# A change to a kernel

A Trainium2 kernel in raw Bass. Each change is traced through the code before it is run; then its result is given, and at the end why.

## The inputs

From the reference program:

~~~python
kernel_name = 'mk_seq_postln_d1_jaxref_r8_22b9d2'
_drawn_inputs = setup_inputs
def setup_inputs(seed: int=0):
    np.random.seed(seed)
    _w = jnp.asarray
    def _L0_attn_setup():
        import jax, jax.numpy as jnp
        import numpy as np
        B, S, E, H = (8, 128, 128, 16)
        EPS = 0.001
        key = jax.random.key(seed)
        ks = jax.random.split(key, 5)
        x = jax.random.normal(ks[0], (B, S, E), dtype=jnp.float32)
        Wq = jax.random.normal(ks[1], (E, E), dtype=jnp.float32) * 0.02
        Wk = jax.random.normal(ks[2], (E, E), dtype=jnp.float32) * 0.02
        Wv = jax.random.normal(ks[3], (E, E), dtype=jnp.float32) * 0.02
        rel_table = jax.random.normal(ks[4], (2 * S - 1, H), dtype=jnp.float32) * 0.02
        gamma = jnp.ones((E,), dtype=jnp.float32)
        beta = jnp.zeros((E,), dtype=jnp.float32)
        return {'x': x, 'Wq': Wq, 'Wk': Wk, 'Wv': Wv, 'rel_table': rel_table, 'gamma': gamma, 'beta': beta}
    _L0_attn_in = _L0_attn_setup()
    def _L0_ffn_setup():
        import jax, jax.numpy as jnp
        import numpy as np
        TOP_K = 4
        key = jax.random.key(seed)
        ks = jax.random.split(key, 5)
        B, T, D = (2, 128, 128)
        P, PD = (32, 32)
        return {'x': jax.random.normal(ks[0], (B, T, D), dtype=jnp.float32), 'hasher_w': jax.random.normal(ks[1], (PD, D), dtype=jnp.float32) * 0.03, 'keys': jax.random.normal(ks[2], (P, PD), dtype=jnp.float32) * 0.1, 'values_down': jax.random.normal(ks[3], (P, D, PD), dtype=jnp.float32) * 0.01, 'values_up': jax.random.normal(ks[4], (P, PD, D), dtype=jnp.float32) * 0.01, 'scale': jnp.full((1,), 0.1, dtype=jnp.float32)}
    _L0_ffn_in = _L0_ffn_setup()
    _d = {'L0_attn_x': _L0_attn_in['x'], 'L0_attn_Wq': _L0_attn_in['Wq'], 'L0_attn_Wk': _L0_attn_in['Wk'], 'L0_attn_Wv': _L0_attn_in['Wv'], 'L0_attn_rel_table': _L0_attn_in['rel_table'], 'L0_attn_gamma': _L0_attn_in['gamma'], 'L0_attn_beta': _L0_attn_in['beta'], 'L0_ffn_hasher_w': _L0_ffn_in['hasher_w'], 'L0_ffn_keys': _L0_ffn_in['keys'], 'L0_ffn_values_down': _L0_ffn_in['values_down'], 'L0_ffn_values_up': _L0_ffn_in['values_up'], 'L0_ffn_scale': _L0_ffn_in['scale']}
    _x0 = _d['L0_attn_x']
    _d['L0_attn_x'] = jax.random.normal(jax.random.fold_in(jax.random.key(seed), 1), (4, 512, 128), dtype=_x0.dtype)
    del _x0
    return _d
def setup_inputs(seed=0):
    import zlib
    import numpy as np
    out = dict(_drawn_inputs(seed))
    spreads = {'L0_attn_gamma': (1.0, 0.2), 'L0_attn_beta': (0.0, 0.1)}
    factors = {'L0_attn_Wq': 8.0,
     'L0_attn_Wk': 8.0,
     'L0_ffn_hasher_w': 42.005,
     'L0_ffn_keys': 41.407,
     'L0_ffn_values_down': 44.173,
     'L0_ffn_values_up': 40.714}
    for name, (base, spread) in spreads.items():
        noise = np.random.default_rng([zlib.crc32(name.encode()), seed]).standard_normal(out[name].shape)
        drawn = base * np.exp(spread * noise) if base else spread * noise
        out[name] = jnp.asarray(drawn.astype(out[name].dtype))
    for name, factor in factors.items():
        out[name] = (out[name] * factor).astype(out[name].dtype)
    return out
~~~

## The kernel

This version passes the check below. Parts that the changes do not touch are left out, as marked.

~~~python
import concourse.bass as bass
from concourse import mybir
from contextlib import ExitStack
def bass_postln_attention_product_key_ffn(nc, x, w_q, w_k, w_v, rel_table, gamma, beta,
                                          hasher_w, keys, values_down, values_up, ffn_scale, out):
    F32, BF16 = mybir.dt.float32, mybir.dt.bfloat16
    ALU, ACT, AX = mybir.AluOpType, mybir.ActivationFunctionType, mybir.AxisListType
    B, S, E = x.shape
    H = rel_table.shape[1]
    D = E // H
    P = 128
    C = S // P
    J = 4
    G = H // J
    U = G * C
    NE, PD = keys.shape
    NJ = P // PD
    FJ = NE // NJ
    TOPK = 4
    PARTS = 3
# ... lines 21 to 27 stand in the diff
    TILE = 32
    EPS_ATTENTION, EPS_LN = 1e-3, 1e-5
    def constant_from(h):
        return min(max(-(-(LAST - S + HPB + HPB * h) // HPB), 0), H)
    CG = sum(constant_from((g + 1) * J - 1) == 0 for g in range(G))
# ... lines 33 to 36 left out
    with ctx:
        def sb(name, shape, dt=F32):
            return ctx.enter_context(nc.sbuf_tensor(name, shape, dt))
        def pb(name, shape, dt=F32):
            return ctx.enter_context(nc.psum_tensor(name, shape, dt))
        def sem(name):
            return ctx.enter_context(nc.semaphore(name))
        ident, ident_bf = sb("ident", [P, P]), sb("ident_bf", [P, P], BF16)
        minus_half, zeros = sb("minus_half", [P, C]), sb("zeros", [P, NE])
# ... lines 46 to 68 left out
        attn = sb("attn", [P, C, E])
        bias_t = sb("bias_t", [P, 2, S])
# ... lines 71 to 76 stand in the diff
        sdiff, sexp = sb("sdiff", [P, C, NE]), sb("sexp", [P, C, NE])
        above, ties, rank = sb("above", [P, C, NE]), sb("ties", [P, C, NE]), sb("rank", [P, C, NE])
        keep, mask, wexp = sb("keep", [P, C, NE]), sb("mask", [P, C, NE]), sb("wexp", [P, C, NE])
        n_above, wsum, winv, wscale = sb("n_above", [P, C]), sb("wsum", [P, C]), sb("winv", [P, C]), sb("wscale", [P, C])
        w_tok, w_t = sb("w_tok", [P, C, NE]), sb("w_t", [P, P])
        w_rows = sb("w_rows", [P, FJ, S])
        tanh_sb = sb("tanh_sb", [P, 3, S])
        hid = sb("hid", [P, FJ, S])
        y, y_out = sb("y", [P, C, E]), sb("y_out", [P, C, E])
# ... lines 86 to 89 left out
        si_ps = pb("si_ps", [P, S])
        stack_dram = nc.dram_tensor("stack_dram", [B, 2, H, D * PARTS * PARTS, S], BF16, kind="Internal").ap()
# ... lines 92 to 105 left out
        bias_mm, bias_copied, bias_turned, bias_kept = (
            sem("bias_mm"), sem("bias_copied"), sem("bias_turned"), sem("bias_kept"))
        scores_ready, probs_ready, pv_done = sem("scores_ready"), sem("probs_ready"), sem("pv_done")
        sm_ready, max_ready = sem("sm_ready"), sem("max_ready")
        shift_chain, shift_split = sem("shift_chain"), sem("shift_split")
        v_ready, o_copied, rsum_ready = sem("v_ready"), sem("o_copied"), sem("rsum_ready")
        xb_ready = sem("xb_ready")
        misc_ready, misc_done, hidden_made = sem("misc_ready"), sem("misc_done"), sem("hidden_made")
# ... lines 114 to 159 stand in the diff
            return f * FJ + (j + 1)
        def down_bank(t, j):
            return st_ps[:, j % 3, :] if isinstance(t, int) and t == B else mi_ps[:, :]
        def score_bank(k):
            return 1 if k == U * J - 1 else k % 3
# ... lines 165 to 180 stand in the diff
            return [(st_ps[:, 0, :], st_ps[:, 1, :], st_ps[:, 2, :]), (ov_ps[:, :], mi_ps[:, :], si_ps[:, :])][b % 2]
        def bias_banks(g):
            return [(st_ps[:, 0, :], st_ps[:, 2, :]), (st_ps[:, 1, :], st_ps[:, 0, :])][(g - CG) % 2]
        def is0(t):
            return isinstance(t, int) and t == 0
# ... lines 186 to 196 stand in the diff
            def load_slice(t, g):
                if not is0(t):
                    sp.wait_ge(scores_ready, (t - 1) * (J * U) + J * C * (g + 1))
                    apart(sp)
                for a, stack in enumerate((q_stack, k_stack)):
                    src = stack_dram[t, a, g * J:(g + 1) * J]
                    sp.dma_start(stack[0:TERMS, g * J:(g + 1) * J, :], src.rearrange("h r s -> r h s")) \
                      .then_inc(stack_loaded[g], 16)
# ... lines 205 to 224 left out
            for a in range(2):
                sp.wait_ge(prep_split, 3 * a + 3)
                rows = stack_dram[0, a, 0:J].rearrange("h (d i j) s -> (h d) i j s", i=PARTS, j=PARTS)
                for n in range(PARTS):
                    dst = rows[:, :, n, :] if a == 0 else rows[:, n, :, :]
# ... lines 230 to 233 left out
            for b in range(B):
                for a in range(2):
# ... lines 236 to 238 left out
                    for n in range(PARTS):
                        dst = rows[:, :, n, :] if a == 0 else rows[:, n, :, :]
                        sp.dma_start(dst, parts[h0 * D:, b, a]).then_inc(parts_written[b], 16)
                if b == 0:
                    sp.wait_ge(parts_written[0], 2 * PARTS * 16)
                    for g in range(1, G):
                        load_slice(0, g)
                    sp.dma_start(gamma_sb[:], bass.AP(gamma.tensor, 0, [[0, P], [1, E]])).then_inc(rows_loaded, 16)
                    sp.dma_start(scale_sb[:], bass.AP(ffn_scale.tensor, 0, [[0, P], [1, 1]])).then_inc(rows_loaded, 16)
                if b == B - 2:
                    load_shift(0, 0)
            sp.dma_start(down_sb[:], values_down.rearrange("n d p -> d n p")).then_inc(experts_loaded, 16)
# ... lines 251 to 257 stand in the diff
                    load_shift(t, 1)
# ... lines 259 to 286 stand in the diff
            def split_shift(t, g):
                n, m = t * G + g, neg_max[:, g % 2, :]
                pool.wait_ge(max_ready, n * (J * C) + J * C)
                if not (is0(t) and g == 0):
                    pool.wait_ge(misc_ready, shift_job(t, g - 1, is_misc) if g else shift_job(t - 1, G - 1, is_misc))
                    apart(pool)
                nc.gpsimd.tensor_copy(shift_parts[:, 0, :], m).then_inc(shift_chain, 1)
                pool.wait_ge(shift_chain, n * 3 + 1)
                nc.gpsimd.tensor_sub(shift_res[:], m, shift_parts[:, 0, :]).then_inc(shift_chain, 1)
                pool.wait_ge(shift_chain, n * 3 + 2)
                apart(pool)
                nc.gpsimd.tensor_copy(shift_parts[:, 1, :], shift_res[:]).then_inc(shift_chain, 1)
                pool.wait_ge(shift_chain, n * 3 + 3)
                nc.gpsimd.tensor_sub(shift_parts[:, 2, :], shift_res[:], shift_parts[:, 1, :]).then_inc(shift_split, 1)
            def fetch_values(t, g):
                if not is0(t):
                    pool.wait_ge(pv_done, (t - 1) * U + C * (g + 1))
                    apart(pool)
# ... lines 305 to 321 stand in the diff
                nc.gpsimd.tensor_tensor(hid[:, j], hid[:, j], w_rows[:, j], ALU.mult).then_inc(weighed, 1)
            nc.gpsimd.memset(ident[:], 0.0).then_inc(consts_made, 1)
# ... lines 324 to 341 left out
            for b in range(B):
                pool.wait_ge(prep_mm, 4 * b + 1)
                nc.gpsimd.tensor_tensor(x_sb[:, b], x_sb[:, b], beta_sb[:].unsqueeze(1).to_broadcast([P, C, E]),
                                        ALU.add).then_inc(xb_ready, 1)
# ... lines 346 to 357 stand in the diff
                if attention:
                    split_shift(t, 1)
# ... lines 360 to 365 stand in the diff
                    nc.gpsimd.tensor_tensor(z[:], z[:], gamma_sb[:].unsqueeze(1).to_broadcast([P, C, E]),
# ... lines 367 to 373 stand in the diff
                    split_shift(t, 2)
                if experts:
                    pool.wait_ge(dve_step, dve_at(f, "top"))
                    nc.gpsimd.tensor_tensor(sdiff[:], sim[:], top[:, :, 0:1].to_broadcast([P, C, NE]),
                                            ALU.subtract).then_inc(pool_step, 1)
                if attention:
                    if more:
# ... lines 381 to 401 stand in the diff
                return nc.scalar.activation(dst, src, ACT.Copy, scale=scale)
            for b in range(B):
# ... lines 404 to 406 left out
                for a, made in enumerate((q_made, k_made)):
                    act.wait_ge(prep_mm, 4 * b + 2 + a)
                    copy(parts[:, b, a, 0, :], made).then_inc(prep_copied, 1)
# ... lines 410 to 418 left out
            def bias_copy(g):
# ... lines 420 to 424 left out
                made = bias_banks(g)[0][:, 0:n * HPB].rearrange("p (r a) -> p r a", r=n)
# ... lines 426 to 451 left out
            def exp(t, u, j):
                n = t * U + u
                act.wait_ge(scores_ready, J * n + j + 1)
                if j == 0 and not (is0(t) and u < 2):
# ... lines 456 to 467 stand in the diff
                if name == "x1t":
                    act.wait_ge(side_ready, job(t, name, is_side))
                    copy(x1_t[:], si_ps[:]).then_inc(side_done, 1)
                    return
                if name == "sim":
                    act.wait_ge(side_ready, job(t, name, is_side))
                    copy(sim[:].rearrange("p c n -> p (c n)"), si_ps[:, 0:C * NE]).then_inc(side_done, 1)
                    return
                act.wait_ge(misc_ready, job(t, name, is_misc))
                if name == "wt":
                    copy(w_t[:], mi_ps[:, 0:P]).then_inc(misc_done, 1)
# ... lines 479 to 488 stand in the diff
                                expert_copy(t, name)
                for u in range(U):
                    before, behind = JOBS.get(u, ([], []))
                    if attention:
# ... lines 493 to 501 stand in the diff
                        nc.scalar.activation(sexp[:], sdiff[:], ACT.Exp).then_inc(act_step, 1)
                    if attention:
                        exp(t, u, J - 1)
                    copies(behind)
            rounds(act, round_)
        @block.vector
        def _(dve):
# ... lines 509 to 520 left out
            def maximum(t, pos, c):
                n, g = t * U + pos, (pos // J) % G
                dve.wait_ge(sm_ready, C * n + c + 1)
                if pos % J == 0 and c == 0 and not (is0(t) and pos // J < 2):
                    dve.wait_ge(shift_split, t * G + pos // J - 1)
# ... lines 526 to 536 stand in the diff
                    dve.wait_ge(side_ready, job(in_round, name, is_side))
                else:
                    dve.wait_ge(misc_ready, job(in_round, name, is_misc))
                bank, done = (si_ps, side_done) if is_side(name) else (mi_ps, misc_done)
                o = bank[:].rearrange("p (c j w) -> p c j w", c=C, j=J)
                n = t * G + g
                nc.vector.reciprocal(rsum[:], o[:, :, :, D]).then_inc(rsum_ready, 1)
                dve.wait_ge(rsum_ready, n + 1)
# ... lines 545 to 560 stand in the diff
                i.then_inc(dve_step, 1)
            def flat(a):
                return a[:].rearrange("p c n -> p (c n)")
            def hidden(t, j):
                dve.wait_ge(act_step, act_at(t - 1, f"tanh{j}"))
                nc.vector.scalar_tensor_tensor(out=hid[:, j], in0=tanh_sb[:, j % 3, :], scalar=1.0, in1=down_bank(t, j),
                                               op0=ALU.add, op1=ALU.mult).then_inc(hidden_made, 1)
            def tail_norms(f):
                def normed(k, dst, n):
                    dve.wait_ge(pool_step, pool_at(f, k + "pow"))
                    for c in range(C):
                        i = nc.vector.tensor_scalar(dst[:, c, :], z[:, c, :], mv[:, c, 0:1], rstd[:, c:c + 1],
# ... lines 573 to 585 stand in the diff
                                        ALU.mult).then_inc(tail_made, 1)
                dve.wait_ge(tail_made, 3)
                nc.vector.tensor_tensor(z[:], z[:], x_sb[:, f], ALU.add).then_inc(tail_made, 1)
                dve.wait_ge(tail_made, 4)
                stats_of(f, "b", z)
                mv_of(f, "b")
                normed("b", x1, 5)
            def expert_steps(t, u, s, attention):
                f = t - 1
                at = (u, s)
# ... lines 596 to 646 left out
                elif at == (9, 1):
                    after(f, "winv")
                    step(nc.vector.tensor_scalar(wscale[:], winv[:], half_scale[:, 0:1], None, ALU.mult))
                    after(f, "wscale")
                    step(nc.vector.tensor_tensor(w_tok[:], wexp[:], wscale[:].unsqueeze(2).to_broadcast([P, C, NE]),
                                                 ALU.mult))
# ... lines 653 to 695 stand in the diff
            pitch = rel_t[:, :].ap[0][0]
            def prep(b):
# ... lines 698 to 734 left out
            def values(t, u):
                n, g, kc = t * U + u, u // C, u % C
                if kc == 0:
                    pe.wait_ge(v_ready, t * G + g + 1)
                    if not (is0(t) and g == 0):
                        pe.wait_ge(o_copied, t * G + g)
                pe.wait_ge(probs_ready, J * n + J)
                for j in range(J):
                    i = nc.tensor.matmul(ov_ps[j * TILE:(j + 1) * TILE, :], v_cur[:, kc, g * J + j, :],
                                         probs[:, u % 2, j, :], start=(kc == 0), stop=(kc == C - 1))
# ... lines 745 to 755 stand in the diff
                    i = nc.tensor.matmul(si_ps[:, c * P:(c + 1) * P], hid[:, j, c * P:(c + 1) * P], up_sb[:, j, :],
                                         start=(j == 0 and c == 0), stop=(j == FJ - 1), skip_group_check=True)
                if j == FJ - 1:
                    i.then_inc(side_ready, 1)
# ... lines 760 to 778 stand in the diff
                elif int(name[4:]) >= 3:
                    pe.wait_ge(hidden_made, hidden_count(f, int(name[4:]) - 3))
                if name.startswith("o"):
                    g = int(name[1:])
                    pe.wait_ge(o_copied, (f if g == G - 1 else t) * G + g + 1)
# ... lines 784 to 801 left out
                elif name == "wt":
                    pe.wait_ge(dve_step, dve_at(f, "w"))
                    i = turn(bank[:, 0:P], w_tok[:].rearrange("p c n -> p (c n)"), ident[:])
                else:
                    j = int(name[4:])
                    if j == 0:
                        pe.wait_ge(experts_loaded, 32)
# ... lines 809 to 818 stand in the diff
            early_maxima(3)
            pe.wait_ge(rel_loaded, 16)
            pe.wait_ge(prep_copied, 4 * (B - 1) + 4)
            pe.wait_ge(prep_split, 3 * (2 * (B - 2) + 1) + 1)
# ... lines 823 to 844 left out
            for g in range(CG, G):
# ... lines 846 to 848 left out
                for kc in range(C):
# ... lines 850 to 855 left out
                        i.then_inc(bias_mm, 1)
                    early_maxima(1)
# ... lines 858 to 880 stand in the diff
                    def score(*heads):
                        for j in heads:
                            if attention:
                                scores(t, u, j)
                    score(0)
                    maxima(0)
                    score(1, 2)
                    maxima(1)
                    if u and attention:
                        values(t, u - 1)
                    elif u == 0 and experts:
                        values(t - 1, U - 1)
                    maxima(2)
                    jobs(before)
                    score(3)
# ... lines 896 to 905 stand in the diff
    import numpy as np
    import concourse.bacc as bacc
# ... lines 908 to 914 left out
        args.append(nc.dram_tensor(name, a.shape, _mybir.dt.from_np(a.dtype), kind="ExternalInput").ap())
# ... lines 916 to 919 left out
~~~

## The check

Each version is built for the chip and then run in the instruction-level simulator with its race detector on. The run must end, and the outputs must be finite and agree with the reference within bounds. A version can fail by a data race, a semaphore race, a deadlock, NaN or inf, wrong values, a read of memory that it has not written, or a refusal by the build. The simulator fills memory that was never written with NaN and refuses most reads of bytes that still belong to an earlier tile.

## Change 1, to the kernel above

~~~diff
--- before.py
+++ after.py
@@ -21,7 +21,8 @@
     TERMS = PARTS * PARTS * D
     SHIFT_ROW = 96
     SCORE_SCALE = float(E) ** -0.5
-    LEAD = 8
+    LEAD = 7
+    EARLY = 22
     HPB = S // H
     LAST = rel_table.shape[0] - 1
     NWIN = S
@@ -71,6 +72,8 @@
         bias_v = sb("bias_v", [P, C, H, B, D])
         z = sb("z", [P, C, E])
         stats, mv = sb("stats", [P, C, 6]), sb("mv", [P, C, 2])
+        late_stats, late_mv = sb("late_stats", [P, C, 6]), sb("late_mv", [P, C, 2])
+        late_veps, late_rstd = sb("late_veps", [P, C]), sb("late_rstd", [P, C])
         veps, rstd = sb("veps", [P, C]), sb("rstd", [P, C])
         x1, x1_t = sb("x1", [P, C, E]), sb("x1_t", [P, S])
         sim, top = sb("sim", [P, C, NE]), sb("top", [P, C, 8])
@@ -114,46 +117,55 @@
         side_ready, side_done = sem("side_ready"), sem("side_done")
         dve_step, pool_step, act_step = sem("dve_step"), sem("pool_step"), sem("act_step")
         w_loaded = [sem(f"w_loaded{j}") for j in range(FJ)]
-        tail_made = sem("tail_made")
+        tail_made, late_step, late_pool = sem("tail_made"), sem("late_step"), sem("late_pool")
         weighed, tail_weighed = sem("weighed"), sem("tail_weighed")
         w_written, y_made, y_stored = sem("w_written"), sem("y_made"), sem("y_stored")
-        MAXIMA = [3] * 6 + [4] * 4 + [5] * 6
-        assert sum(MAXIMA) == U * C and len(MAXIMA) == U
-        def maxima_of(u, more):
-            first = LEAD * C + sum(MAXIMA[:u])
-            return [divmod(k, C) for k in range(first, first + MAXIMA[u]) if more or k < U * C]
-        JOBS = {0: ([], ["o3"]), 2: (["shift1"], []), 4: ([], ["o0"]), 5: ([], ["x1t"]),
+        MAXIMA, MAXIMA_FIRST = [C] * U, [C + 1] * (LEAD * C - EARLY) + [C] * (U - LEAD * C + EARLY)
+        def maxima_of(t, u, more):
+            counts, first = (MAXIMA_FIRST, EARLY) if is0(t) else (MAXIMA, LEAD * C)
+            first += sum(counts[:u])
+            return [divmod(k, C) for k in range(first, first + counts[u]) if more or k < U * C]
+        JOBS = {0: (["up0", "up1"], ["o3"]), 1: (["up2", "up3"], []), 2: (["shift1", "up4"], ["up5"]),
+                3: (["up6"], ["up7"]), 4: ([], ["o0"]), 5: ([], ["x1t"]),
                 6: (["sim", "shift2"], ["down0"]), 7: ([], ["down1"]), 8: ([], ["o1", "down2"]),
-                9: ([], ["wt", "down3"]), 10: (["shift3"], ["down4"]), 11: (["up0"], ["down5"]),
-                12: (["up1", "up2"], ["down6"]), 13: (["up3", "up4"], ["down7"]),
-                14: (["shift0", "up5"], ["o2", "up6", "up7"])}
+                9: (["shift3"], ["wt", "down3"]), 10: ([], ["down4"]), 11: ([], ["down5"]),
+                12: ([], ["down6"]), 13: ([], ["o2", "down7"]), 14: (["shift0"], [])}
         OWN = ("shift0", "shift1", "shift2", "shift3", "o0", "o1", "o2")
-        SIDE = ("o3", "o0", "x1t", "sim", "o1", f"up{FJ - 1}")
+        SIDE = ("o0", "x1t", "sim", "o1", f"up{FJ - 1}")
         def is_misc(n):
             return n[:2] != "up" and n not in SIDE
         def is_kept(n):
             return is_misc(n) and n[:4] != "down"
         def is_side(n):
             return n in SIDE
-        def here(n, attention, experts, more):
-            return (attention if n in OWN else experts) and (more or n != "shift0")
+        FIRST, SECOND, EVERY = (True, False, True, False), (True, True, True, False), (True, True, True, True)
+        LAST_ONE, TAIL = (True, True, False, True), (False, True, False, True)
+        def here(n, attention, experts, more, late):
+            return (late if n[:2] == "up" else attention if n in OWN else experts) and (more or n != "shift0")
+        def jobs_of(kind):
+            return [n for u in sorted(JOBS) for half in JOBS[u] for n in half if here(n, *kind)]
         def job(t, name, counted):
-            first, every, last, tail = (
-                [n for u in sorted(JOBS) for half in JOBS[u] for n in half if here(n, *kind) and (counted(n) or n == name)]
-                for kind in ((True, False, True), (True, True, True), (True, True, False), (False, True, False)))
-            own = 1 if counted(name) else 0
-            many = [len([n for n in names if counted(n)]) for names in (first, every, last)]
+            kinds = (FIRST, SECOND, EVERY, LAST_ONE, TAIL)
+            n = [len([x for x in jobs_of(kind) if counted(x)]) for kind in kinds]
+            rounds_before = {0: [0] * 5, 1: [1, 0, 0, 0, 0], B - 1: [1, 1, B - 3, 0, 0], B: [1, 1, B - 3, 1, 0],
+                             B + 1: [1, 1, B - 3, 1, 1]}
             prologue = 0 if counted is is_side else 1
-            if isinstance(t, int) and t == 0:
-                return prologue + first.index(name) + own
-            if isinstance(t, int) and t == B:
-                return prologue + many[0] + (B - 2) * many[1] + many[2] + tail.index(name) + own
-            names = last if isinstance(t, int) and t == B - 1 else every
-            return (t - 1) * many[1] + (prologue + many[0] + names.index(name) + own)
+            if isinstance(t, int):
+                before = prologue + sum(a * b for a, b in zip(n, rounds_before.get(t, [1, 1, t - 2, 0, 0])))
+                kind = {0: FIRST, 1: SECOND, B - 1: LAST_ONE, B: TAIL}.get(t, EVERY)
+            else:
+                kind = EVERY
+            if isinstance(t, int) and t == B + 1:
+                return before + 1
+            names = jobs_of(kind)
+            inside = len([x for x in names[:names.index(name)] if counted(x)]) + (1 if counted(name) else 0)
+            if isinstance(t, int):
+                return before + inside
+            return (t - 2) * n[2] + (prologue + n[0] + n[1] + inside)
         def shift_job(t, g, counted):
             if g:
                 return job(t, f"shift{g}", counted)
-            return 1 if isinstance(t, int) and t == 0 else job(t - 1, "shift0", counted)
+            return 1 if is0(t) else job(t - 1, "shift0", counted)
         TAIL_VECTOR = [j for j in range(FJ) if j % 3 != 2]
         TAIL_POOL = [j for j in range(FJ) if j % 3 == 2]
         def hidden_count(f, j):
@@ -165,16 +177,21 @@
         def scores_since(k):
             return next(n for n in range(1, 5) if score_bank((k - n) % (U * J)) == score_bank(k))
         DVE_STEPS = ["astats", "amv", "bstats", "bmv", "top", "above", "ties", "n_above", "rank", "keep", "mask",
-                     "wexp", "wsum", "winv", "wscale", "w", "cstats", "cmv"]
+                     "wexp", "wsum", "winv", "wscale", "w"]
+        LATE_STEPS = ["cstats", "cmv"]
         POOL_STEPS = ["bias", "aeps", "acentre", "apow", "ascale", "gamma", "resid", "beps", "bcentre", "bpow",
-                      "bscale", "sdiff", "ceps", "ccentre", "cpow"]
+                      "bscale", "sdiff"]
+        LATE_POOL = ["ceps", "ccentre", "cpow"]
         ACT_STEPS = ["tanh0", "sexp"] + [f"tanh{j}" for j in range(1, FJ)]
         def dve_at(f, name):
-            return f * len(DVE_STEPS) + (DVE_STEPS.index(name) + 1)
-        POOL_TAIL = ["aeps", "apow", "beps", "bpow", "sdiff", "ceps", "cpow"]
+            names = LATE_STEPS if name in LATE_STEPS else DVE_STEPS
+            return f * len(names) + (names.index(name) + 1)
+        POOL_TAIL, LATE_POOL_TAIL = ["aeps", "apow", "beps", "bpow", "sdiff"], ["ceps", "cpow"]
         def pool_at(f, name):
-            names = POOL_TAIL if isinstance(f, int) and f == B - 1 else POOL_STEPS
-            return f * len(POOL_STEPS) + (names.index(name) + 1)
+            tail = isinstance(f, int) and f == B - 1
+            if name in LATE_POOL:
+                return f * len(LATE_POOL) + ((LATE_POOL_TAIL if tail else LATE_POOL).index(name) + 1)
+            return f * len(POOL_STEPS) + ((POOL_TAIL if tail else POOL_STEPS).index(name) + 1)
         def act_at(f, name):
             return f * len(ACT_STEPS) + (ACT_STEPS.index(name) + 1)
         def prep_banks(b):
@@ -186,11 +203,12 @@
         def apart(engine):
             engine.sem_inc(waits_met, 1)
         def rounds(engine, round_):
-            round_(0, True, False, True)
-            with engine.Fori(1, B - 1) as t:
-                round_(t, True, True, True)
-            round_(B - 1, True, True, False)
-            round_(B, False, True, False)
+            round_(0, *FIRST)
+            round_(1, *SECOND)
+            with engine.Fori(2, B - 1) as t:
+                round_(t, *EVERY)
+            round_(B - 1, *LAST_ONE)
+            round_(B, *TAIL)
         block = ctx.enter_context(nc.Block())
         @block.sync
         def _(sp):
@@ -251,7 +269,7 @@
             sp.dma_start(up_sb[:], values_up.rearrange("(j n) p d -> (n p) j d", j=FJ)).then_inc(experts_loaded, 16)
             for b in range(1, B):
                 sp.wait_ge(parts_written[b], 2 * PARTS * 16)
-            def round_(t, attention, experts, more):
+            def round_(t, attention, experts, more, late):
                 if attention:
                     if not is0(t):
                         load_slice(t, G - 1)
@@ -259,28 +277,30 @@
                     if more:
                         load_slice(t + 1, 0)
                     load_shift(t, 2)
-                    if more:
-                        load_slice(t + 1, 1)
+                if late:
+                    store(t - 2)
+                if attention and more:
+                    load_slice(t + 1, 1)
                 if experts:
-                    f = t - 1
                     sp.wait_ge(misc_done, job(t, "wt", is_kept))
                     apart(sp)
                     sp.dma_start(w_dram.rearrange("n c q -> c n q"), w_t[:, :]).then_inc(w_written, 16)
                 if attention:
                     load_shift(t, 3)
                 if experts:
-                    sp.wait_ge(w_written, f * 16 + 16)
+                    sp.wait_ge(w_written, (t - 1) * 16 + 16)
                     for j in range(FJ):
                         src = bass.AP(w_dram.tensor, j * NJ * S, [[S, NJ], [0, PD], [1, S]])
                         sp.dma_start(w_rows[:, j, :], src).then_inc(w_loaded[j], 16)
                 if attention and more:
                     load_slice(t + 1, 2)
                     load_shift(t + 1, 0)
-                if experts:
-                    sp.wait_ge(y_made, t)
-                    apart(sp)
-                    sp.dma_start(out[t - 1].rearrange("(c p) e -> p c e", p=P), y_out[:]).then_inc(y_stored, 16)
+            def store(f):
+                sp.wait_ge(y_made, f + 1)
+                apart(sp)
+                sp.dma_start(out[f].rearrange("(c p) e -> p c e", p=P), y_out[:]).then_inc(y_stored, 16)
             rounds(sp, round_)
+            store(B - 1)
             sp.wait_ge(y_stored, 16 * B + 1)
         @block.gpsimd
         def _(pool):
@@ -305,17 +325,19 @@
                 nc.gpsimd.tensor_copy(v_cur[:, :, g * J:(g + 1) * J, 0:D],
                                       v_all[:, :, g * J:(g + 1) * J, t, :]).then_inc(v_ready, 1)
             def norm(f, k, eps, dst, src, centre=True):
-                pool.wait_ge(dve_step, dve_at(f, k + "mv"))
+                made, done = (late_step, late_pool) if k == "c" else (dve_step, pool_step)
+                m, v, scale = (late_mv, late_veps, late_rstd) if k == "c" else (mv, veps, rstd)
+                pool.wait_ge(made, dve_at(f, k + "mv"))
                 apart(pool)
-                nc.gpsimd.tensor_scalar(veps[:], mv[:, :, 1], eps, None, ALU.add).then_inc(pool_step, 1)
+                nc.gpsimd.tensor_scalar(v[:], m[:, :, 1], eps, None, ALU.add).then_inc(done, 1)
                 if centre:
-                    nc.gpsimd.tensor_tensor(dst, src, mv[:, :, 0:1].to_broadcast([P, C, E]), ALU.subtract) \
-                        .then_inc(pool_step, 1)
-                pool.wait_ge(pool_step, pool_at(f, k + "eps"))
-                nc.gpsimd.tensor_tensor(rstd[:], veps[:], minus_half[:], ALU.pow).then_inc(pool_step, 1)
+                    nc.gpsimd.tensor_tensor(dst, src, m[:, :, 0:1].to_broadcast([P, C, E]), ALU.subtract) \
+                        .then_inc(done, 1)
+                pool.wait_ge(done, pool_at(f, k + "eps"))
+                nc.gpsimd.tensor_tensor(scale[:], v[:], minus_half[:], ALU.pow).then_inc(done, 1)
                 if centre:
-                    pool.wait_ge(pool_step, pool_at(f, k + "pow"))
-                    return nc.gpsimd.tensor_tensor(dst, dst, rstd[:].unsqueeze(2).to_broadcast([P, C, E]), ALU.mult)
+                    pool.wait_ge(done, pool_at(f, k + "pow"))
+                    return nc.gpsimd.tensor_tensor(dst, dst, scale[:].unsqueeze(2).to_broadcast([P, C, E]), ALU.mult)
             def weigh(f, t, j):
                 pool.wait_ge(hidden_made, hidden_count(f, j))
                 pool.wait_ge(w_loaded[j], f * 16 + 16)
@@ -346,12 +368,12 @@
             for g in range(G):
                 fetch_values(0, g)
             split_shift(0, 0)
-            def round_(t, attention, experts, more):
+            def round_(t, attention, experts, more, late):
                 f = t - 1
                 if attention and not is0(t):
                     fetch_values(t, G - 1)
                 if experts and attention:
-                    pool.wait_ge(side_done, job(t, "o3", is_side))
+                    pool.wait_ge(misc_done, job(t, "o3", is_kept))
                     nc.gpsimd.tensor_tensor(z[:].rearrange("p c (h d) -> p c h d", d=D),
                                             attn[:].rearrange("p c (h d) -> p c h d", d=D),
                                             bias_v[:, :, :, f, :], ALU.add).then_inc(pool_step, 1)
@@ -360,6 +382,7 @@
                 if experts and not attention:
                     norm(f, "a", EPS_ATTENTION, None, None, centre=False)
                     norm(f, "b", EPS_LN, None, None, centre=False)
+                    late_norm(t - 2)
                 elif experts:
                     norm(f, "a", EPS_ATTENTION, z[:], z[:]).then_inc(pool_step, 1)
                     pool.wait_ge(pool_step, pool_at(f, "ascale"))
@@ -367,7 +390,11 @@
                                             ALU.mult).then_inc(pool_step, 1)
                     pool.wait_ge(pool_step, pool_at(f, "gamma"))
                     nc.gpsimd.tensor_tensor(z[:], z[:], x_sb[:, f], ALU.add).then_inc(pool_step, 1)
+                    if late:
+                        pool.wait_ge(late_step, dve_at(f - 1, "cstats"))
                     norm(f, "b", EPS_LN, x1[:], z[:]).then_inc(pool_step, 1)
+                    if late:
+                        late_norm(t - 2)
                 if attention:
                     if more:
                         fetch_values(t + 1, 0)
@@ -381,21 +408,24 @@
                         fetch_values(t + 1, 1)
                     split_shift(t, 3)
                 if experts:
-                    for j in range(FJ - 2) if attention else TAIL_POOL:
+                    for j in range(FJ // 2) if attention else TAIL_POOL:
                         weigh(f, t, j)
-                if attention and more:
-                    fetch_values(t + 1, 2)
-                if experts and attention:
-                    weigh(f, t, FJ - 2)
-                if attention and more:
-                    split_shift(t + 1, 0)
-                if experts and attention:
-                    weigh(f, t, FJ - 1)
-                    pool.wait_ge(y_stored, f * 16 + 1)
-                    norm(f, "c", EPS_LN, y_out[:], y[:]).then_inc(y_made, 1)
-                elif experts:
-                    norm(f, "c", EPS_LN, None, None, centre=False)
+                if attention:
+                    if more:
+                        fetch_values(t + 1, 2)
+                    if experts:
+                        for j in range(FJ // 2, FJ - 2):
+                            weigh(f, t, j)
+                    if more:
+                        split_shift(t + 1, 0)
+                    if experts:
+                        for j in range(FJ - 2, FJ):
+                            weigh(f, t, j)
+            def late_norm(f):
+                pool.wait_ge(y_stored, f * 16 + 1)
+                norm(f, "c", EPS_LN, y_out[:], y[:]).then_inc(y_made, 1)
             rounds(pool, round_)
+            norm(B - 1, "c", EPS_LN, None, None, centre=False)
         @block.scalar
         def _(act):
             def copy(dst, src, scale=1.0):
@@ -456,12 +486,12 @@
                     act.wait_ge(pv_done, n - 1)
                 nc.scalar.activation(probs[:, u % 2, j, :], st_ps[:, score_bank(u * J + j), :], ACT.Exp,
                                      scale=SCORE_SCALE).then_inc(probs_ready, 1)
-            def o_copy(t, g):
+            def o_copy(t, g, in_round):
                 act.wait_ge(pv_done, t * U + C * (g + 1))
                 if not (is0(t) and g == 0):
                     name = f"o{(g - 1) % G}"
-                    act.wait_ge(*((side_ready, job(t, name, is_side)) if is_side(name) else
-                                  (misc_ready, job(t, name, is_misc))))
+                    act.wait_ge(*((side_ready, job(in_round, name, is_side)) if is_side(name) else
+                                  (misc_ready, job(in_round, name, is_misc))))
                 copy(o_sb[:], ov_ps[:]).then_inc(o_copied, 1)
             def expert_copy(t, name):
                 f = t - 1
@@ -479,10 +509,10 @@
                 else:
                     j = int(name[4:])
                     nc.scalar.activation(tanh_sb[:, j % 3, :], down_bank(t, j), ACT.Tanh, scale=0.5).then_inc(act_step, 1)
-            def round_(t, attention, experts, more):
+            def round_(t, attention, experts, more, late):
                 def copies(half):
                     for name in half:
-                        if name.startswith("shift") and here(name, attention, experts, more):
+                        if name.startswith("shift") and here(name, attention, experts, more, late):
                             shift_copy(*((t, int(name[5:])) if name != "shift0" else (t + 1, 0)))
                         elif name in ("x1t", "sim", "wt") or name.startswith("down"):
                             if experts:
@@ -493,9 +523,9 @@
                         for j in range(J - 1):
                             exp(t, u, j)
                     if u == 0 and experts:
-                        o_copy(t - 1, G - 1)
+                        o_copy(t - 1, G - 1, t - 1)
                     if u and u % C == 0 and attention:
-                        o_copy(t, u // C - 1)
+                        o_copy(t, u // C - 1, t)
                     copies(before)
                     if u == 7 and experts:
                         act.wait_ge(pool_step, pool_at(t - 1, "sdiff"))
@@ -526,11 +556,10 @@
                 col = (pos % J) * C + c
                 nc.vector.tensor_reduce(neg_max[:, g % 2, col:col + 1], sm_ps[:, c % 2, :], AX.X, ALU.max,
                                         negate=True).then_inc(max_ready, 1)
-            for pos in range(LEAD):
-                if pos == J:
+            for k in range(EARLY):
+                if k == J * C:
                     split(B - 1)
-                for c in range(C):
-                    maximum(0, pos, c)
+                maximum(0, *divmod(k, C))
             def attend(t, g, in_round):
                 name = f"o{g}"
                 if is_side(name):
@@ -545,16 +574,20 @@
                 nc.vector.tensor_tensor(attn[:, :, g * J * D:(g + 1) * J * D].rearrange("p c (j d) -> p c j d", d=D),
                                         o[:, :, :, 0:D], rsum[:].unsqueeze(3).to_broadcast([P, C, J, D]),
                                         ALU.mult).then_inc(done, 1)
+            def norm_buffers(k):
+                return (late_stats, late_mv, late_step) if k == "c" else (stats, mv, dve_step)
             def stats_of(f, k, src):
+                into, _, done = norm_buffers(k)
                 for c in range(C):
-                    i = nc.vector.bn_stats(stats[:, c, :], src[:, c, :])
-                i.then_inc(dve_step, 1)
+                    i = nc.vector.bn_stats(into[:, c, :], src[:, c, :])
+                i.then_inc(done, 1)
             def mv_of(f, k):
-                dve.wait_ge(dve_step, dve_at(f, k + "stats"))
+                of, into, done = norm_buffers(k)
+                dve.wait_ge(done, dve_at(f, k + "stats"))
                 apart(dve)
                 for c in range(C):
-                    i = nc.vector.bn_aggr(mv[:, c, :], stats[:, c, :])
-                i.then_inc(dve_step, 1)
+                    i = nc.vector.bn_aggr(into[:, c, :], of[:, c, :])
+                i.then_inc(done, 1)
             def after(f, name):
                 dve.wait_ge(dve_step, dve_at(f, name))
             def step(i):
@@ -573,13 +606,12 @@
                                                     ALU.subtract, ALU.mult)
                     i.then_inc(tail_made, 1)
                     dve.wait_ge(tail_made, n)
-                dve.wait_ge(side_done, job(f + 1, "o3", is_side))
+                dve.wait_ge(misc_done, job(f + 1, "o3", is_kept))
                 nc.vector.tensor_tensor(z[:].rearrange("p c (h d) -> p c h d", d=D),
                                         attn[:].rearrange("p c (h d) -> p c h d", d=D),
                                         bias_v[:, :, :, f, :], ALU.add).then_inc(tail_made, 1)
                 dve.wait_ge(tail_made, 1)
                 stats_of(f, "a", z)
-                dve.wait_ge(y_made, f)
                 mv_of(f, "a")
                 normed("a", z, 2)
                 nc.vector.tensor_tensor(z[:], z[:], gamma_sb[:].unsqueeze(1).to_broadcast([P, C, E]),
@@ -653,43 +685,55 @@
                     if not attention:
                         for j in range(3):
                             hidden(t, j)
-                elif at == (14, 3) and not attention:
-                    for j in TAIL_VECTOR:
-                        dve.wait_ge(hidden_made, hidden_count(f, j))
-                        dve.wait_ge(w_loaded[j], f * 16 + 16)
-                        nc.vector.tensor_tensor(hid[:, j], hid[:, j], w_rows[:, j], ALU.mult).then_inc(tail_weighed, 1)
-                elif at == (15, 0):
-                    dve.wait_ge(side_ready, job(t, f"up{FJ - 1}", is_side))
-                    nc.vector.scalar_tensor_tensor(out=flat(y), in0=flat(x1), scalar=2.0, in1=si_ps[:],
-                                                   op0=ALU.mult, op1=ALU.add).then_inc(side_done, 1)
-                elif at == (15, 1):
-                    dve.wait_ge(side_done, job(t, f"up{FJ - 1}", is_side))
-                    stats_of(f, "c", y)
-                elif at == (15, 2):
-                    mv_of(f, "c")
-                    if not attention:
-                        dve.wait_ge(pool_step, pool_at(f, "cpow"))
-                        dve.wait_ge(y_stored, f * 16 + 1)
-                        for c in range(C):
-                            i = nc.vector.tensor_scalar(y_out[:, c, :], y[:, c, :], mv[:, c, 0:1], rstd[:, c:c + 1],
-                                                        ALU.subtract, ALU.mult)
-                        i.then_inc(y_made, 1)
                 if s == 0 and 7 <= u < 7 + FJ and (attention or u >= 10):
                     hidden(t, u - 7)
-            def round_(t, attention, experts, more):
+            def late_y(f, in_round):
+                dve.wait_ge(side_ready, job(in_round, f"up{FJ - 1}", is_side))
+                nc.vector.scalar_tensor_tensor(out=flat(y), in0=flat(x1), scalar=2.0, in1=si_ps[:],
+                                               op0=ALU.mult, op1=ALU.add).then_inc(side_done, 1)
+            def late_stats_of(f, in_round):
+                dve.wait_ge(side_done, job(in_round, f"up{FJ - 1}", is_side))
+                stats_of(f, "c", y)
+            def round_(t, attention, experts, more, late):
+                if not attention:
+                    late_y(t - 2, t)
+                    late_stats_of(t - 2, t)
+                    mv_of(t - 2, "c")
                 for u in range(U):
-                    maxima = maxima_of(u, more) if attention else []
+                    maxima = maxima_of(t, u, more) if attention else []
                     for s in range(C):
                         if s < len(maxima):
                             maximum(t, *maxima[s])
-                        if attention and s == 0 and u in (5, 9, 15):
-                            g = {5: 0, 9: 1, 15: 2}[u]
+                        if attention and s == 0 and u in (5, 9, 14):
+                            g = {5: 0, 9: 1, 14: 2}[u]
                             attend(t, g, t)
+                        if late and attention:
+                            if (u, s) == (4, 0):
+                                late_y(t - 2, t)
+                            elif (u, s) == (4, 2):
+                                late_stats_of(t - 2, t)
+                            elif (u, s) == (5, 1):
+                                mv_of(t - 2, "c")
                         if experts:
                             expert_steps(t, u, s, attention)
                     for pos_c in maxima[C:]:
                         maximum(t, *pos_c)
             rounds(dve, round_)
+            f = B - 1
+            for j in TAIL_VECTOR:
+                dve.wait_ge(hidden_made, hidden_count(f, j))
+                dve.wait_ge(w_loaded[j], f * 16 + 16)
+                nc.vector.tensor_tensor(hid[:, j], hid[:, j], w_rows[:, j], ALU.mult).then_inc(tail_weighed, 1)
+            dve.wait_ge(y_made, B - 1)
+            late_y(f, B + 1)
+            late_stats_of(f, B + 1)
+            mv_of(f, "c")
+            dve.wait_ge(late_pool, pool_at(f, "cpow"))
+            dve.wait_ge(y_stored, f * 16 + 1)
+            for c in range(C):
+                i = nc.vector.tensor_scalar(y_out[:, c, :], y[:, c, :], late_mv[:, c, 0:1], late_rstd[:, c:c + 1],
+                                            ALU.subtract, ALU.mult)
+            i.then_inc(y_made, 1)
         @block.tensor
         def _(pe):
             mi_bf = mi_ps[:, :].bitcast(BF16)
@@ -745,11 +789,14 @@
                 i.then_inc(pv_done, 1)
             def turn(dst, src, idn):
                 return nc.tensor.transpose(dst, src, idn)
-            def up(f, j, tail):
-                if tail and j in TAIL_VECTOR:
-                    pe.wait_ge(tail_weighed, TAIL_VECTOR.index(j) + 1)
-                elif tail:
-                    pe.wait_ge(weighed, f * FJ + TAIL_POOL.index(j) + 1)
+            def up(f, j, in_round):
+                if j == 0:
+                    count = job(in_round, f"up{FJ - 1}", is_side) - 1
+                    if not isinstance(in_round, int) or count > 0:
+                        pe.wait_ge(side_done, count)
+                if isinstance(f, int) and f == B - 1:
+                    pe.wait_ge(*((tail_weighed, TAIL_VECTOR.index(j) + 1) if j in TAIL_VECTOR else
+                                 (weighed, f * FJ + TAIL_POOL.index(j) + 1)))
                 else:
                     pe.wait_ge(weighed, hidden_count(f, j))
                 for c in range(C):
@@ -760,19 +807,17 @@
             def misc(t, name, kind):
                 f = t - 1
                 if name.startswith("up"):
-                    j = int(name[2:])
-                    if j == 0:
-                        pe.wait_ge(side_done, job(t, f"up{FJ - 1}", is_side) - 1)
-                    up(f, j, not kind[0])
+                    up(t - 2, int(name[2:]), t)
                     return
                 bank, ready = (si_ps, side_ready) if is_side(name) else (mi_ps, misc_ready)
                 if is_side(name):
-                    pe.wait_ge(side_done, job(t, name, is_side) - 1)
+                    count = job(t, name, is_side) - 1
+                    if not isinstance(t, int) or count > 0:
+                        pe.wait_ge(side_done, count)
                 elif not (name.startswith("down") and down_bank(t, 0) is not mi_ps and isinstance(t, int) and t == B):
                     count = job(t, name, is_kept)
                     pe.wait_ge(misc_done, count - 1 if is_kept(name) else count)
-                    names = [n for u in sorted(JOBS) for half in JOBS[u] for n in half
-                             if is_misc(n) and here(n, *kind)]
+                    names = [n for n in jobs_of(kind) if is_misc(n)]
                     last = names[names.index(name) - 1] if names[0] != name else name
                     if last != name and last.startswith("down"):
                         pe.wait_ge(hidden_made, hidden_count(f, int(last[4:])))
@@ -809,10 +854,10 @@
                     i = nc.tensor.matmul(down_bank(t, j), down_sb[:, j * NJ:(j + 1) * NJ, :], x1_t[:],
                                          start=True, stop=True)
                 i.then_inc(ready, 1)
-            early = [(pos, c) for pos in range(LEAD) for c in range(C)]
+            early = [divmod(k, C) for k in range(EARLY)]
             def early_maxima(n, most=J * C + 2):
                 for _ in range(n):
-                    if early and LEAD * C - len(early) < most:
+                    if early and EARLY - len(early) < most:
                         maximum_scores(0, *early.pop(0))
             for b in range(B):
                 prep(b)
@@ -858,23 +903,24 @@
                 if g > CG:
                     bias_turn(g - 1)
             bias_turn(G - 1)
-            early_maxima(LEAD * C)
+            early_maxima(EARLY)
             pe.wait_ge(prep_split, 3 * (2 * B - 2) + 1)
             pe.wait_ge(consts_made, 8)
             pe.wait_ge(shift_split, 1)
             turn(mi_bf[:, 0:P], shift_parts[:].rearrange("p i n -> p (i n)"), ident_bf[:]) \
                 .then_inc(misc_ready, 1)
-            early_maxima(LEAD * C, LEAD * C)
+            early_maxima(EARLY, EARLY)
             pe.wait_ge(bias_kept, G - CG + 1)
             pe.wait_ge(prep_split, 3 * (2 * B - 1) + 1)
-            def round_(t, attention, experts, more):
+            def round_(t, attention, experts, more, late):
+                kind = (attention, experts, more, late)
                 def jobs(half):
                     for name in half:
-                        if here(name, attention, experts, more) and (attention or name[:2] != "up"):
-                            misc(t, name, (attention, experts, more))
+                        if here(name, *kind):
+                            misc(t, name, kind)
                 for u in range(U):
                     before, behind = JOBS.get(u, ([], []))
-                    todo = maxima_of(u, more) if attention else []
+                    todo = maxima_of(t, u, more) if attention else []
                     def maxima(k):
                         for pos_c in todo[k:k + 1]:
                             maximum_scores(t, *pos_c)
@@ -896,10 +942,9 @@
                     maxima(3)
                     jobs(behind)
                     maxima(4)
-                if not attention:
-                    for j in range(FJ):
-                        misc(t, f"up{j}", (attention, experts, more))
             rounds(pe, round_)
+            for j in range(FJ):
+                up(B - 1, j, B + 1)
 _INS = ["L0_attn_x", "L0_attn_Wq", "L0_attn_Wk", "L0_attn_Wv", "L0_attn_rel_table", "L0_attn_gamma", "L0_attn_beta",
         "L0_ffn_hasher_w", "L0_ffn_keys", "L0_ffn_values_down", "L0_ffn_values_up", "L0_ffn_scale"]
 def kernel(**inputs):
~~~

### Trace

1. Hunks in order.
- Constants: `LEAD = 7`, `EARLY = 22`.
- SBUF: new `late_stats`, `late_mv`, `late_veps`, `late_rstd`.
- Semaphores `late_step` and `late_pool`; `MAXIMA`/`MAXIMA_FIRST`; a new `JOBS`, in which the ups move to u=0..3 with f=t-2; `o3` leaves `SIDE`, so it moves from bank `si_ps` to `mi_ps`; `job` is rewritten over five round kinds.
- Step lists: the "c" norm gets its own counts.
- `rounds`: 0, 1, loop 2..B-2, B-1, B.
- SP: `store(t - 2)` moves, and `store(B - 1)` follows the rounds.
- Pool: `norm` picks its buffers, `late_norm` is added, and the `weigh` calls are split 4/2/2.
- ACT: `o_copy` gets `in_round`.
- DVE: early maxima by k, `late_y`, `late_stats_of`, `attend` of g=2 at u=14, and the y_made wait leaves `tail_norms`.
- PE: `up(f, j, in_round)`, the misc waits, and the final ups.

2. Sizes: B=4, S=512, C=4, G=4, J=4, U=16, FJ=8. `MAXIMA_FIRST` is six entries of 5 and ten of 4, which sum to 70. 22+70=92, and 28+64=92, so round 1 starts exactly where round 0 stopped. The last round starts at 28, and `k < U * C` stops it after u=8, since 28+36=64. The count closes.

3. Does shift1 have its maxima? It needs k up to 31. In round 0, 22+5+5=32 are issued before u=2, while shift1 is in the first half of u=2. In later rounds 28+4+4=36. `split_shift(t, 1)` can be met, and the DVE maxima up to k=31 do not depend on shift1. Group 3 of neg_max shares its slot with group 1 and starts at k=48, behind the wait on shift_split. No cycle.

4. Counts in `job`. Side order in EVERY: up7, o0, x1t, sim, o1, which is 5. FIRST has o0 and o1, 2. SECOND has 4, LAST_ONE 5, TAIL 3. For t=2 as an int, `[1, 1, 0]` gives 2+4=6; the register form gives (t-2)*5+6, the same. Round 3 starts at 11, round 4 at 16, and B+1 returns 19+1=20. In the final ups `count` is 19, exactly the increments of side_done so far. `o0` of round 0 is side job 1 and its count of 0 skips the wait. These agree.

5. Is x1 overwritten before the deferred `late_y` reads it? In round t, `late_y(t - 2, t)` runs at (4, 0) and cstats at (4, 2), after `dve.wait_ge(side_done, ...)`. Pool writes x1 of f=t-1 in `norm(f, "b", ...)`, which now follows `pool.wait_ge(late_step, dve_at(f - 1, "cstats"))`, and f-1 is t-2. In round 4 the DVE calls `late_y(2, 4)` and `late_stats_of` before `tail_norms`, the latter with its own wait. Ordered.

6. Do y, late_mv and y_out hold? `late_norm(t - 3)` reads y in round t-1 before Pool's sdiff. ACT waits for sdiff before sexp, and the sexp result feeds the DVE softmax chain (some of its lines are left out), so the DVE write of y in round t follows. At the very end, `dve.wait_ge(y_made, B - 1)` needs 3, met by `late_norm(2)` in round 4. `pool.wait_ge(y_stored, f * 16 + 1)` with f=2 needs stores 0 and 1, issued in rounds 2 and 3. The dropped y_made wait guarded mv, which "c" no longer uses.

7. Is hid overwritten before the deferred ups read it? `hidden(t, 0)` comes at u=7, after tanh0, after down0 on PE at u=6, while up7 is at u=3. The Trainium skill's TensorE page says that matmuls start and complete in program order, so down0's increment covers the ups. In the tail the ups of f=2 are still at u=0..3 and down0 is at u=6. Ordered.

8. Now the `mi_ps` bank, which gains o3. Misc order in EVERY: o3, shift1, shift2, down0, down1, down2, shift3, wt, down3..down6, o2, down7, shift0. For a kept job PE waits `misc_done` at `count - 1`. Downs do not increment misc_done; their last reader is the DVE's `hidden`, which increments hidden_made. The guard for that reader is `if last != name and last.startswith("down")`, with `last = names[names.index(name) - 1] if names[0] != name else name`.
From round 2 to 3: shift0 is last in round 2, its `last` is down7, so PE waits for hidden 7. The o3 after it waits for shift0's misc_done. Closed.

9. What of round 3 to 4? LAST_ONE has more=False, so `here("shift0", ...)` is false, and the round's misc list ends with o2, down7. down7 of t=3 is written to `down_bank(3, 7)`, which is `mi_ps`. The list of TAIL begins with o3, so `names[0] == name`, `last = name`, and no hidden_made wait is issued.
The readers of down7's result are ACT's tanh7 and the DVE's `hidden(3, 7)` at (14, 0), with `in1=down_bank(t, j)`. Is the second ordered before o3 writes mi_ps in round 4, u=0?

10. Each PE wait between down7 and o3:
- `misc_done` at count-1 is met by `attend(3, 2, 3)`, which the DVE issues at (14, 0) before `hidden(3, 7)`, so it covers nothing after it.
- `pe.wait_ge(o_copied, (f if g == G - 1 else t) * G + g + 1)` needs 3*4+4=16, from ACT's `o_copy(3, 3, 3)`. ACT is past tanh7 there, so ACT's read is covered. Its waits are pv_done and misc_ready of o2, both from PE; neither carries the DVE's hidden 7.
- The ups before o3 are up0 and up1 of f=2. They wait for `weighed` at 17 and 18, which reach hidden 0 and 1. Weighed 24, which would carry hidden 7, is only awaited by up7 at u=3, after o3. up0's side_done wait is for 18-1-1: side jobs up to o1 of round 3, done at u=9.
- The maxima of round 3 end after u=8, so u=14 and u=15 hold no sm handshake with the DVE. The scores and values there wait on ACT results of attention.
Nothing printed orders `hidden(3, 7)` before o3.

11. Correction to the side_done figure in step 10: round 4 begins at 16 and up7 is job 17, so the wait is for 16. It is still only the end of round 3's side jobs, and the finding stands.

12. Was the earlier layout covered? There o3 was in `SIDE`, on `si_ps`, and o2 came after down7 (u=14 against u=13), so its `last` was down7 and the wait was issued. Moving o2 ahead of down7 and o3 onto `mi_ps` removed both covers. Lines 784 to 801, which hold o3's matmul or turn, are left out; no wait seen supplies the edge.

13. Remaining places. SP: `store(t - 2)` waits on y_made from `late_norm`, which needs the DVE's cmv at (5, 1), fed by up7 at u=3; none of these needs the slice (t+1, 1) loaded after it, first used at k=80, u=13. No cycle. `attend` of o2 at u=14 follows PE's o2 at u=13. The new SBUF tiles are under 200 bytes per partition. All new Pool operands are in SBUF.

14. Weighing. Counts, deferred buffers and progress close. One access does not: PE's o3 write into `mi_ps` in the tail against the DVE read of down7's result in the same bank. In time the DVE read probably comes first, so values would likely be right, but a detector working on ordering should report it; the Trainium skill's PSUM page also asks for a semaphore guard per bank. The forecast is a data race at the start of the last round.

Verdict before the run: it fails with a data race (chance of passing: 14 in 100).

### Result

The version deadlocked.

~~~text
DeadlockException: Deadlock detected!
simulate(): machine quiescent with 49 timeline(s) still parked — deadlock:
  core 0 I-1107: parked on SemWait { wait: SyncWait { sync_type: semaphore, id: 147, ant_name: Some("misc_ready"), wait_mode: sem_ge_imm, wait_value: Some(20), wait_reg: None }, receive_overhead_ns: 8 }
  core 0 I-182: parked on SemWait { wait: SyncWait { sync_type: semaphore, id: 148, ant_name: Some("misc_done"), wait_mode: sem_ge_imm, wait_value: Some(13), wait_reg: None }, receive_overhead_ns: 0 }
  core 0 I-1990: parked on SemWait { wait: SyncWait { sync_type: semaphore, id: 139, ant_name: Some("sm_ready"), wait_mode: sem_ge_imm, wait_value: Some(149), wait_reg: None }, receive_overhead_ns: 7 }
[cut]
~~~

## Trying a fix

The excerpt, cut after three waits, shows a cycle in round 1. Misc jobs there run from o3 = 7 to o2 = 19, down7 = 20, shift0 = 21, so `misc_ready` 20 is ACT waiting for down7. Before down7 PE needs `misc_done` 12, the increment of `attend(1, 2, 1)`. The DVE reaches that only at (14, 0), after a maximum waiting for `sm_ready` 149 = 4*37+1, k=84, which PE issues at u=14, behind down7 at u=13. `misc_done` 13, likely SP's, is shift0's. `13: ([], ["o2", "down7"])` closes the cycle. Swapping the two names would hang on hidden 7 instead. A repair must put o2 after down7 and beyond u=14's first maximum, with attend later. That also restores the hidden_made edge missing at trace step 9, which moving only attend would leave open.

~~~diff
--- before.py
+++ after.py
@@ -130,5 +130,5 @@
                 6: (["sim", "shift2"], ["down0"]), 7: ([], ["down1"]), 8: ([], ["o1", "down2"]),
                 9: (["shift3"], ["wt", "down3"]), 10: ([], ["down4"]), 11: ([], ["down5"]),
-                12: ([], ["down6"]), 13: ([], ["o2", "down7"]), 14: (["shift0"], [])}
+                12: ([], ["down6"]), 13: ([], ["down7"]), 14: (["shift0"], ["o2"])}
         OWN = ("shift0", "shift1", "shift2", "shift3", "o0", "o1", "o2")
         SIDE = ("o0", "x1t", "sim", "o1", f"up{FJ - 1}")
@@ -705,6 +705,6 @@
                         if s < len(maxima):
                             maximum(t, *maxima[s])
-                        if attention and s == 0 and u in (5, 9, 14):
-                            g = {5: 0, 9: 1, 14: 2}[u]
+                        if attention and s == 0 and u in (5, 9, 15):
+                            g = {5: 0, 9: 1, 15: 2}[u]
                             attend(t, g, t)
                         if late and attention:
~~~

down7 now needs only wt's `misc_done` and hidden 6, both reachable before u=14. shift0 waits for hidden 7 after u=14's first maxima are out, and o2 follows it. In round 3, o2 follows down7 directly and waits for hidden 7; round 4's o3 then waits for o2's attend. `job` derives the moved counts from `JOBS`. The deferred rounds 2 to 4 may never have run, so left-out lines could still hide a race there. Chance of passing: 76 in 100.

The patched version passed the check.

The pass confirms that moving o2 behind u=14 and attend to u=15 removes the cycle, and that the deferred rounds hold in the simulator; the patched version was not run on a chip. The patch cures the fault and gives up only o2's place ahead of down7 and the attend one step earlier. It also restores the `hidden_made` edge before o3, though no run tested that edge alone. The owner of the `misc_done` wait was a guess at the left-out `load_shift`. The try's "A repair must" is too strong for the hang alone: by the printed waits, o2 left at u=13 with its attend at (13, 1), after `hidden(t, 6)`, would also break the cycle, though it would leave the race at o3 open.

## Why change 1 failed

Each engine meets its waits in program order, so a wait must not need an increment that another engine reaches only after something the waiting engine issues later. The rule comes from the code. Before the change o2 stood behind down7 at u=14 and its attend at u=15, so down7's full count did not include that attend. A chip would hang too; the Trainium skill's hang page names unsatisfiable semaphore waits as a cause.

The trace in hindsight. Step 13 stopped short: "`attend` of o2 at u=14 follows PE's o2 at u=13". That order holds, but it shows only that attend's input exists. The step did not ask whether anything on PE between o2 and the first `maximum_scores` of u=14 needs attend's increment. Step 14's claim that "progress" closes rests on this and is false.

Step 8 listed the order "o2, down7, shift0" but applied `count - 1` to kept jobs only. It did not evaluate `pe.wait_ge(misc_done, count - 1 if is_kept(name) else count)` for down7, whose full count includes o2's attend. Step 12 saw that o2 had moved ahead of down7 and looked only for lost ordering, not for a new wait.

The race of steps 9 to 14, o3 in the tail against `hidden(3, 7)`, was not reached, since round 1 already stops. The patched version does not have it: its last attention round ends down7, o2, so o2's `last` is down7 and PE waits on `hidden_made` before o2, and so before o3.

To carry over. When jobs whose waits count on a shared semaphore are reordered, evaluate each job's full wait count in every kind of round, and check that no instruction owing a counted increment is queued behind something that the waiting engine issues only after that wait.
